# A change to a kernel

A Trainium2 kernel in raw Bass. Each change is traced through the code before it is run; then its result is given, and at the end why.

## The inputs

The reference program's inputs, by name, type and shape:

~~~text
x: float32 [2, 2048, 512]
ctx_1024: float32 [2, 154, 512]
mask_Bx1xSxS2_ik1: int32 [2, 1, 2048, 154]
L0_attn_w_qkv: float32 [1536, 512]
L0_attn_b_qkv: float32 [1536]
L0_attn_w_o: float32 [512, 512]
L0_attn_b_o: float32 [512]
L0_xattn_W_q: float32 [512, 512]
L0_xattn_b_q: float32 [512]
L0_xattn_W_k: float32 [512, 512]
L0_xattn_b_k: float32 [512]
L0_xattn_W_v: float32 [512, 512]
L0_xattn_b_v: float32 [512]
L0_xattn_W_o: float32 [512, 512]
L0_xattn_b_o: float32 [512]
L0_ffn_W_r: float32 [512, 512]
L0_ffn_W_k: float32 [512, 512]
L0_ffn_W_v: float32 [512, 512]
L0_ffn_mu_r: float32 [512]
L0_ffn_mu_k: float32 [512]
~~~

## The kernel

This version passes the check below. Parts that the changes do not touch are left out, as marked.

~~~python
import numpy as np
import concourse.bass as bass
from concourse import mybir
from concourse.alu_op_type import AluOpType as ALU
F32 = mybir.dt.float32
F32R = mybir.dt.float32r
I32 = mybir.dt.int32
ACT = mybir.ActivationFunctionType
P = 128
B, S, D = 2, 2048, 512
KT = D // P
CTX = 154
HEADS, DK = 16, D // 16
HPG = P // DK
# ... lines 15 to 17 left out
GT = 256
TPG = GT // P
NG = B * S // GT
# ... lines 21 to 24 left out
EPS = 1e-5
# ... lines 26 to 34 left out
        self.up = (self.sem, step)
    def at(self, n, k=None):
        return self.sem, (n * self.per + (self.per if k is None else k)) * self.step
class Map:
    def __init__(self, nc):
        self.nc, self.at, self.end = nc, -(-nc.sbuf_base // 32) * 32, nc.sbuf_usable_end
# ... lines 41 to 60 left out
def three_pass(pe, out, sta, mov, first=True, last=True):
    pe.matmul(out, sta[0], mov[0], start=first, stop=False, skip_group_check=True)
    pe.matmul(out, sta[0], mov[1], start=False, stop=False, skip_group_check=True)
    return pe.matmul(out, sta[1], mov[0], start=False, stop=last, skip_group_check=True)
# ... lines 65 to 70 left out
def prologue(nc, io, mem, banks, weights, kv, m_in, xt, x_ring, place, fold_in):
# ... lines 72 to 93 left out
    for b in range(B):
        row = b * CTX
        while row < b * CTX + P:
            n, to = min(b * CTX + P - row, P - row % P), row - b * CTX
            placements.append((v_first[to:to + n, b, :], v_raw[row % P:row % P + n, row // P, :]))
            row += n
    for j in range(HPG):
        for b in range(B):
            row = b * CTX + P
            while row < (b + 1) * CTX:
                n, to = min((b + 1) * CTX - row, P - row % P), j * DK + row - b * CTX - P
# ... lines 105 to 108 left out
    with ExitStack() as ctx:
        flag = lambda name, per=1, step=1: Flag(nc, ctx, name, per, step)
# ... lines 111 to 127 left out
        def sp_program(sp):
            def load(j):
                if j >= RING:
                    sp.wait_ge(*split_lo.at(j - RING))
                    sp.wait_ge(*summed.at(j - RING))
                sp.dma_start(x_in[j % RING][:], io["x_rows"][j * P:(j + 1) * P, :]).then_inc(*x_here[j % RING].up)
            for j in range(RING):
                load(j)
            sp.dma_start(ctx_t[:], wide("ctx_cols")).then_inc(*ctx_in.up)
            sp.dma_start(w_v[:], wide("cross_wv")).then_inc(*wv_in.up)
            sp.dma_start(w_k[:], wide("cross_wk")).then_inc(*wk_in.up)
            sp.dma_start(bv_row[:], io["rows"][3:4, :].broadcast_to([P, D])).then_inc(*bv_in.up)
            sp.dma_start(col_sb[:], io["cols"]).then_inc(*cols_in.up)
            for j in range(RING, 5 * RING):
                load(j)
            sp.wait_ge(*v_sum.at(0))
            sp.wait_ge(*zeroed.at(0))
            for dst, src in placements:
                sp.dma_start(dst, src).then_inc(*placed.up)
            for j in range(5 * RING, TILES):
                load(j)
            sp.wait_ge(*gram_mm.at(TILES - 1))
            sp.wait_ge(*split_lo.at(TILES - 1))
            sp.wait_ge(*summed.at(TILES - 1))
            sp.dma_start(xt_in[:], wide("x_cols")[:, :, 0:GT]).then_inc(*xt_here.up)
            sp.wait_ge(*placed.at(0))
        def act_program(act):
# ... lines 155 to 160 left out
            def weight_high(i):
                raw, hi, _ = weights[early[i]]
                act.wait_ge(*w_here[early[i]].at(0))
                act.activation(hi[:], raw[:], ACT.Copy).then_inc(*w_high.up)
            def take_sums(b):
                act.wait_ge(*gram_mm.at((b + 1) * HALF - 1))
                for i in range(1, KT, 2):
                    c0 = min(i * P, D - 2 * P)
                    act.activation(g[b][:, i, c0:D], gram[b][i][:, c0:D], ACT.Copy).then_inc(*g_act.up)
# ... lines 170 to 174 left out
            for r, name in enumerate(("self_bk", "self_bv", "self_bo")):
                act.dma_start(f[name][:], io["rows"][r:r + 1, :].broadcast_to([P, D])).then_inc(*fold_in.up)
# ... lines 177 to 198 left out
        def dve_program(dve):
            def low(*tiles):
                for j in tiles:
# ... lines 202 to 205 left out
                    dve.tensor_tensor(x_lo[i][:], x_in[i][:], f32(x_hi[i][:]), ALU.subtract).then_inc(*split_lo.up)
            def weight_low(i):
                raw, hi, lo = weights[early[i]]
                dve.wait_ge(*w_high.at(i))
                dve.tensor_tensor(lo[:], raw[:], f32(hi[:]), ALU.subtract).then_inc(*w_low.up)
            def take_sums(b):
                dve.wait_ge(*gram_mm.at((b + 1) * HALF - 1))
                for i in range(0, KT, 2):
                    c0 = min(i * P, D - 2 * P)
                    dve.tensor_copy(g[b][:, i, c0:D], gram[b][i][:, c0:D]).then_inc(*g_dve.up)
# ... lines 216 to 222 left out
            def take_t(*parts):
                for i in parts:
                    dve.wait_ge(*t_mm.at(0, i + 1))
                    dve.scalar_tensor_tensor(t[0][:, i, :], f["self_bv"][:], f["s_col"][:, 0, i:i + 1], t_bank[i][:],
                                             ALU.mult, ALU.add).then_inc(*t_ok.up)
            low(0, 1, 2, 3, 4, 5, 6, 7)
            dve.wait_ge(*bv_in.at(0))
            for r, (r0, rn) in enumerate(rows_of):
                dve.wait_ge(*v_mm.at(0, r + 1))
                dve.tensor_tensor(v_raw[0:rn, r, :], gram[1][r][0:rn, :], bv_row[0:rn, :],
                                  ALU.add).then_inc(*v_sum.up)
# ... lines 234 to 246 left out
            dve.tensor_scalar(s_part[:], f["self_bv"][:], float(S) / P, None, ALU.mult).then_inc(*s_part_ok.up)
            for k in range(KT):
                dve.wait_ge(*s_part_ok.at(0, k + 1))
                dve.scalar_tensor_tensor(s_part[:], f["self_wv"][:, k, :], f["s_col"][:, 0, k:k + 1], s_part[:],
                                         ALU.mult, ALU.add).then_inc(*s_part_ok.up)
# ... lines 252 to 259 left out
            for q in range(KT):
                dve.wait_ge(*u_ok.at(0, q + 1))
                if q == 0:
                    dve.tensor_scalar(c_part[:], u0[:, q, :], col_sb[:, q:q + 1], None, ALU.mult).then_inc(*c_part_ok.up)
                else:
                    dve.wait_ge(*c_part_ok.at(0, q))
                    dve.scalar_tensor_tensor(c_part[:], u0[:, q, :], col_sb[:, q:q + 1], c_part[:],
                                             ALU.mult, ALU.add).then_inc(*c_part_ok.up)
            take_sums(1)
            dve.wait_ge(*xt_high.at(0))
            dve.tensor_tensor(xt_lo[:], xt_in[:], f32(xt_hi[:]), ALU.subtract).then_inc(*xt_low.up)
            for i in range(KT):
                dve.wait_ge(*m_out.at(0, i + 1))
                dve.tensor_tensor(t[0][:, i, i * P:(i + 1) * P], t[0][:, i, i * P:(i + 1) * P], ident[:],
                                  ALU.add).then_inc(*m_eye.up)
                dve.wait_ge(*m_high.at(0, i + 1))
                dve.tensor_tensor(m_lo[:, i, :], t[0][:, i, :], f32(m_hi[:, i, :]), ALU.subtract).then_inc(*m_low.up)
            take_mirror(1)
            dve.wait_ge(*c_mm.at(0))
            dve.tensor_tensor(c_row[:], c_bank[:], f["self_bo"][:], ALU.add).then_inc(*c_ok.up)
        def pool_program(pool):
# ... lines 281 to 285 left out
            def add(j):
# ... lines 287 to 290 left out
                pool.tensor_tensor(x_sum[:, b, :], x_sum[:, b, :], x_in[j % RING][:], ALU.add).then_inc(*summed.up)
# ... lines 292 to 304 left out
        def pe_program(pe):
            def sums(*tiles):
                for j in tiles:
# ... lines 308 to 311 left out
                    for r in range(KT):
                        c0 = min(r * P, D - 2 * P)
                        cols = slice(r * P, (r + 1) * P)
# ... lines 315 to 363 left out
            for q in range(KT):
                cols = slice(q * P, (q + 1) * P)
# ... lines 366 to 390 left out
def main_tiles(mem):
# ... lines 392 to 399 left out
    tile["prob_t"] = mem.place("prob_t", [P, HPG + 1, GT])
    tile["ot_hi"], tile["ot_lo"] = mem.pair("o_t", [P, HG, GT])
    for i in range(2):
        tile[f"x2_{i}"] = mem.place(f"x2_{i}", [P, TPG, D])
    tile["x2t"] = mem.place("x2_t", [P, KT, 1 + GT])
    tile["diff"] = mem.place("diff", [P, KT, GT])
    tile["gate"] = mem.place("gate_then_y", [P, TPG, D])
    for g in "kr":
        tile["mix_" + g] = mem.raw_pair("mix_" + g, [P, KT, GT])
    relu = mem.shared("relu", [P, KT, GT])
    ka_hi = mem.place("k_act_hi", [P, KT, GT], F32R)
    square = mem.shared("square", [P, KT, GT])
    tile["k_act"] = relu, square, ka_hi, mem.place("k_act_lo", [P, KT, GT], F32R)
    return tile
def layers(nc, io, mem, tile, psum, weights, kv, m_in, xt, park, fold, out):
# ... lines 415 to 428 left out
    d0, d1 = (x[:] for x in psum[3:5])
    LAST = NG - 1
    rest_t, value = rv_bank[:, 0:GT], rv_bank[:, GT:2 * GT]
    live = lambda n: 0 <= n < NG
    batch = lambda n: n // GPB
    halves = lambda bank: bank[:].rearrange("p (k n) -> p k n", k=2)
    by_k = lambda bank: bank[:].rearrange("p (k n) -> p k n", k=KT)
    with ExitStack() as ctx:
        x1, prob, rest, x2 = ([tile[f"{x}{i}"] for i in range(2)] for x in ("x1_", "prob", "rest", "x2_"))
        q, pt, ot_hi, ot_lo, x2t, diff = (tile[x] for x in ("q", "prob_t", "ot_hi", "ot_lo", "x2t", "diff"))
        mixed, mix = ({g: tile["mix_" + g][part] for g in "kr"} for part in (0, slice(1, 3)))
        relu, square, ka_hi, ka_lo = tile["k_act"]
        gate = y3 = tile["gate"]
        mask_in = mem.place("mask_in", [P, TPG, CTX], I32)
        mask_add = [mem.place(f"mask_add{i}", [P, TPG, CTX]) for i in range(2)]
        norm = {k: (mem.place(f"stats_{k}", [P, TPG, 6]), mem.place(f"moments_{k}", [P, TPG, 2]),
                    mem.place(f"var_{k}", [P, TPG]), mem.place(f"rstd_{k}", [P, TPG])) for k in (1, 2, 3)}
        neg_half = mem.place("neg_half", [P, TPG])
        minus_one = mem.place("minus_one", [P, HPG])
        row_min, row_sum, row_inv = (mem.place(x, [P, 2, TPG, HPG]) for x in ("row_min", "row_sum", "row_inv"))
        two = {"y": (d1, d0), "x1": (d1, d0), "q": (d0, d1), "o": (d1, d0), "x2": (d0, d1), "k": (d0, d1), "r": (d1, d0),
# ... lines 450 to 456 stand in the diff
        setup = flag("constants", 4)
        w_here, w_hi_ok, w_lo_ok, bo_here = flag("wv_here", 1, 16), flag("wv_hi"), flag("wv_lo"), flag("bo_here", 1, 16)
        ft_mm, ft_ok = flag("fold_t_mm", KT), flag("fold_t_ok", KT)
        fs_part, fc_part = flag("fold_s_part", 1 + KT), flag("fold_c_part", KT)
        c_parked, m_parked = flag("c_parked", 1, 16), flag("m_parked", 1, 16)
        fkv_mm, fkv_ok = flag("fold_kv_mm"), flag("fold_kv_ok", 2 * KT)
        fu_mm, fu_ok, fc_mm, fc_ok = flag("fold_u_mm", KT), flag("fold_u_ok", KT), flag("fold_c_mm"), flag("fold_c_ok")
        fm_mm, fm_out, fm_eye = (flag(x, KT) for x in ("fold_m_mm", "fold_m_out", "fold_m_eye"))
# ... lines 465 to 467 left out
        y_mm, y_sum = flag("y_mm", TPG), flag("y_sum", TPG)
        ln_stat, ln_mom, ln_ok = ({k: flag(f"{x}{k}", TPG) for k in (1, 2, 3)} for x in ("stat", "mom", "ln"))
        ln_var, ln_rstd = ({k: flag(f"{x}{k}") for k in (1, 2, 3)} for x in ("var", "rstd"))
        tr1_mm, x1t_hi_ok, x1t_lo_ok, x1_bo = flag("tr1_mm", TPG), flag("x1t_hi", TPG), flag("x1t_lo", TPG), flag("x1_bo")
        q_mm, q_out = flag("q_mm", 2), flag("q_out", 2)
        mask_here, mask_ok = flag("mask_here", 1, 16), flag("mask_ok")
        s_mm = flag("s_mm", HG)
        s_min, p_exp, p_inv, p_norm, t_mm, t_out = (
            flag(x, UNITS) for x in ("s_min", "p_exp", "p_inv", "p_norm", "t_mm", "t_out"))
        rest_mm, rest_out, pv_mm, ot_hi_ok, ot_lo_ok = (
            flag(x, HG) for x in ("rest_mm", "rest_out", "pv_mm", "ot_hi", "ot_lo"))
        o_mm, o_sum = flag("o_mm", TPG), flag("o_sum", TPG)
        tr2_mm, x2t_out, carried, diff_ok = flag("tr2_mm", TPG), flag("x2t_out", TPG), flag("carried"), flag("diff_ok")
        mix_ok, mix_hi, mix_lo = ({g: flag(x + g) for g in "kr"} for x in ("mixed_ok_", "mix_hi_", "mix_lo_"))
# ... lines 482 to 487 stand in the diff
                    sp.wait_ge(*mask_ok.at(n - 1))
                sp.dma_start(mask_in[:], io["mask"][n * GT:(n + 1) * GT, :]
                             .rearrange("(t p) c -> p t c", p=P)).then_inc(*mask_here.up)
            def load_x(n):
                sp.wait_ge(*q_mm.at(n - 1))
                sp.dma_start(x_in[:], x_cols[:, :, n * GT:(n + 1) * GT]).then_inc(*x_here.up)
            def load_batch(b):
                sp.wait_ge(*c_parked.at(0))
                sp.wait_ge(*m_parked.at(0))
                sp.wait_ge(*y_mm.at(b * GPB - 1))
                sp.dma_start(m_raw[:], m_park.rearrange("p (k n) -> p k n", k=KT)).then_inc(*m_here.up)
                sp.wait_ge(*y_sum.at(b * GPB - 1))
                sp.dma_start(c_row[:], c_park).then_inc(*c_here.up)
            def store(n):
                sp.wait_ge(*ln_ok[3].at(n))
                sp.dma_start(out[n * GT:(n + 1) * GT, :].rearrange("(t p) d -> p t d", p=P),
                             y3[:]).then_inc(*out_kept.up)
            load_mask(0)
            sp.dma_start(bo_row[:], io["rows"][4:5, :].broadcast_to([P, D])).then_inc(*bo_here.up)
            for n in range(-1, NG + 3):
                a, e = n + 1, n - 2
# ... lines 509 to 515 stand in the diff
                if live(a + 1):
                    load_mask(a + 1)
                    load_x(a + 1)
                if n == 1:
                    sp.wait_ge(*fm_eye.at(0))
                    sp.dma_start(m_park.rearrange("p (k n) -> p k n", k=KT), t1[:]).then_inc(*m_parked.up)
# ... lines 522 to 528 stand in the diff
                act.activation(w["ffn_wv"][0][:], raw["ffn_wv"][:], ACT.Copy).then_inc(*w_hi_ok.up)
            def take_u(*parts):
                for k in parts:
                    act.wait_ge(*fu_mm.at(0, k + 1))
                    act.activation(u1[:, k, :], (d1, d0)[k % 2][:], ACT.Copy).then_inc(*fu_ok.up)
            def take_m(i):
                act.wait_ge(*fm_mm.at(0, i + 1))
                act.activation(t1[:, i, :], m_bank[i], ACT.Copy).then_inc(*fm_out.up)
            def x_high(n):
                act.wait_ge(*x_here.at(n - 1))
                act.activation(xt_hi[:], x_in[:], ACT.Copy).then_inc(*x_hi_ok.up)
            def x1t_high(n, t):
                act.wait_ge(*tr1_mm.at(n, t + 1))
                act.activation(xt_hi[:, :, t * P:(t + 1) * P], by_k(bank("x1", n, t)), ACT.Copy).then_inc(*x1t_hi_ok.up)
            def take_q(n, h):
# ... lines 544 to 546 left out
                for i in range(2):
                    g = 2 * h + i
                    m = act.activation(q[:, g, :], bank("q", n, h)[:, i * GT:(i + 1) * GT], ACT.Identity, bias=bq[:, g:g + 1])
                m.then_inc(*q_out.up)
            def exponentials(n, g, t):
                buf = g % 2
                act.wait_ge(*s_min.at(n, g * TPG + t + 1))
                for h in range(HPG):
                    keys = prob[buf][:, t, h * CTX:(h + 1) * CTX]
                    m = act.activation(keys, keys, ACT.Exp, bias=row_min[:, buf, t, h:h + 1], scale=-1.0,
                                       accum_out=row_sum[:, buf, t, h:h + 1])
                m.then_inc(*p_exp.up)
            def take_turned(n, g, t):
                act.wait_ge(*t_mm.at(n, g * TPG + t + 1))
# ... lines 561 to 572 left out
            def k_relu_half(n, h):
                kt2 = slice(2 * h, 2 * h + 2)
# ... lines 575 to 577 left out
                elif h == 0:
                    act.wait_ge(*m_parked.at(0))
                act.activation(relu[:, kt2, :], halves(bank("k", n, h)), ACT.Relu).then_inc(*k_relu.up)
            def k_high(n, h):
                kt2 = slice(2 * h, 2 * h + 2)
                act.wait_ge(*k_sq.at(n, h + 1))
                act.activation(ka_hi[:, kt2, :], square[:, kt2, :], ACT.Copy).then_inc(*ka_hi_ok.up)
            def r_gate(n, t):
                act.wait_ge(*r_mm.at(n, t + 1))
                if n:
                    act.wait_ge(*out_kept.at(n - 1))
                act.activation(gate[:, t, :], bank("r", n, t)[:], ACT.Tanh, scale=0.5).then_inc(*r_out.up)
            def turned_x2(n, t):
                act.wait_ge(*tr2_mm.at(n, t + 1))
                act.wait_ge(*carried.at(n))
                act.activation(x2t[:, :, 1 + t * P:1 + (t + 1) * P], by_k(bank("x2", n, t)),
                               ACT.Copy).then_inc(*x2t_out.up)
# ... lines 595 to 691 left out
            r_gate(LAST - 2, 0)
# ... lines 693 to 697 left out
            r_gate(LAST - 2, 1)
# ... lines 699 to 701 left out
            o_high(LAST, 2)
            take_turned(LAST, 3, 0)
            mix_high(LAST - 1, "k")
            take_turned(LAST, 3, 1)
            take_rest(LAST, 3)
            k_relu_half(LAST - 1, 0)
            o_high(LAST, 3)
            k_high(LAST - 1, 0)
# ... lines 710 to 719 stand in the diff
                k_relu_half(LAST, h)
                k_high(LAST, h)
            for t in range(TPG):
                r_gate(LAST, t)
        def dve_program(dve):
            def weight_low():
                dve.wait_ge(*w_hi_ok.at(0))
                dve.tensor_tensor(w["ffn_wv"][1][:], raw["ffn_wv"][:], f32(w["ffn_wv"][0][:]),
                                  ALU.subtract).then_inc(*w_lo_ok.up)
            def take_t():
                for i in range(KT):
                    dve.wait_ge(*ft_mm.at(0, i + 1))
                    dve.scalar_tensor_tensor(t1[:, i, :], fold["self_bv"][:], s_col[:, 1, i:i + 1], s_bank[:, i, :],
                                             ALU.mult, ALU.add).then_inc(*ft_ok.up)
            def sum_weights():
                dve.tensor_scalar(s_part[:], fold["self_bv"][:], float(S) / P, None, ALU.mult).then_inc(*fs_part.up)
                for k in range(KT):
                    dve.wait_ge(*fs_part.at(0, k + 1))
                    dve.scalar_tensor_tensor(s_part[:], fold["self_wv"][:, k, :], s_col[:, 1, k:k + 1], s_part[:],
                                             ALU.mult, ALU.add).then_inc(*fs_part.up)
            def take_kv():
                dve.wait_ge(*fkv_mm.at(0))
                for k, r, c in head_blocks():
                    dve.tensor_copy(kv_t1[r, k, r], d0[r, c]).then_inc(*fkv_ok.up)
            def bias_u():
                for k in range(KT):
                    dve.wait_ge(*fu_ok.at(0, k + 1))
                    if k == 0:
                        dve.tensor_scalar(c_part[:], u1[:, k, :], col_sb[:, k:k + 1], None, ALU.mult).then_inc(*fc_part.up)
                    else:
                        dve.wait_ge(*fc_part.at(0, k))
                        dve.scalar_tensor_tensor(c_part[:], u1[:, k, :], col_sb[:, k:k + 1], c_part[:],
                                                 ALU.mult, ALU.add).then_inc(*fc_part.up)
            def take_c():
                dve.wait_ge(*fc_mm.at(0))
                dve.tensor_tensor(fold["c_row"][:], d1[:], fold["self_bo"][:], ALU.add).then_inc(*fc_ok.up)
            def add_one():
                for i in range(KT):
                    cols = slice(i * P, (i + 1) * P)
                    dve.wait_ge(*fm_out.at(0, i + 1))
                    dve.tensor_tensor(t1[:, i, cols], t1[:, i, cols], ident[:], ALU.add).then_inc(*fm_eye.up)
            def make_mask(n):
                dve.wait_ge(*mask_here.at(n))
                dve.tensor_scalar(mask_add[n % 2][:], mask_in[:], 0.0, NEG, ALU.is_equal, ALU.mult).then_inc(*mask_ok.up)
            def moments(key, n, t, rows):
                st, mo, var, _ = norm[key]
                dve.bn_stats(st[:, t, :], rows[:, t, :]).then_inc(*ln_stat[key].up)
                dve.wait_ge(*ln_stat[key].at(n, t + 1))
                dve.bn_aggr(mo[:, t, :], st[:, t, :]).then_inc(*ln_mom[key].up)
                if t == TPG - 1:
                    dve.wait_ge(*ln_mom[key].at(n))
                    if n:
                        dve.wait_ge(*ln_rstd[key].at(n - 1))
                    dve.tensor_scalar(var[:], mo[:, :, 1], EPS, None, ALU.add).then_inc(*ln_var[key].up)
            def normalise(key, n, rows):
                _, mo, _, rs = norm[key]
                dve.wait_ge(*ln_rstd[key].at(n))
                for t in range(TPG):
                    dve.tensor_scalar(rows[:, t, :], rows[:, t, :], mo[:, t, 0:1], rs[:, t:t + 1],
                                      ALU.subtract, ALU.mult).then_inc(*ln_ok[key].up)
            def y_finish(n, t):
                rows = x1[n % 2]
# ... lines 782 to 784 left out
                dve.tensor_tensor(rows[:, t, :], bank("y", n, t)[:], c_row[:], ALU.add).then_inc(*y_sum.up)
                dve.wait_ge(*y_sum.at(n, t + 1))
                moments(1, n, t, rows)
            def x1t_low(n, t):
                cols = slice(t * P, (t + 1) * P)
                dve.wait_ge(*x1t_hi_ok.at(n, t + 1))
                dve.tensor_tensor(xt_lo[:, :, cols], by_k(bank("x1", n, t)), f32(xt_hi[:, :, cols]),
                                  ALU.subtract).then_inc(*x1t_lo_ok.up)
# ... lines 793 to 802 left out
            def o_low(n, g):
                dve.wait_ge(*ot_hi_ok.at(n, g + 1))
                dve.tensor_tensor(ot_lo[:, g, :], value, f32(ot_hi[:, g, :]), ALU.subtract).then_inc(*ot_lo_ok.up)
            def o_finish(n, t):
                rows = x2[n % 2]
                dve.wait_ge(*o_mm.at(n, t + 1))
                dve.wait_ge(*x1_bo.at(n))
                dve.tensor_tensor(rows[:, t, :], bank("o", n, t)[:], x1[n % 2][:, t, :], ALU.add).then_inc(*o_sum.up)
                dve.wait_ge(*o_sum.at(n, t + 1))
                moments(2, n, t, rows)
            def carry(n):
                first, last = x2t[:, :, 0:1], x2t[:, :, GT:GT + 1]
# ... lines 815 to 817 left out
                if n % GPB == 0:
                    dve.memset(first, 0.0).then_inc(*carried.up)
                else:
                    dve.tensor_copy(first, last).then_inc(*carried.up)
            def difference(n):
                dve.wait_ge(*x2t_out.at(n))
                dve.wait_ge(*carried.at(n))
                dve.tensor_tensor(diff[:], x2t[:, :, 1:1 + GT], x2t[:, :, 0:GT], ALU.subtract).then_inc(*diff_ok.up)
            def blend(n, g):
                c0 = {"k": 5 * KT, "r": 4 * KT}[g]
                dve.wait_ge(*diff_ok.at(n))
                if n == 0 and g == "r":
                    dve.wait_ge(*c_parked.at(0))
                elif n:
                    dve.wait_ge(*{"k": k_mm, "r": r_mm}[g].at(n - 1))
                for k in range(KT):
                    m = dve.scalar_tensor_tensor(mixed[g][:, k, :], diff[:, k, :], col_sb[:, c0 + k:c0 + k + 1],
                                                 x2t[:, k, 0:GT], ALU.mult, ALU.add)
                m.then_inc(*mix_ok[g].up)
            def k_mix_low(n):
                dve.wait_ge(*mix_hi["k"].at(n))
                dve.tensor_tensor(mix["k"][1][:], mixed["k"][:], f32(mix["k"][0][:]),
                                  ALU.subtract).then_inc(*mix_lo["k"].up)
            def k_square(n, h):
                kt2 = slice(2 * h, 2 * h + 2)
                dve.wait_ge(*k_relu.at(n, h + 1))
                dve.scalar_tensor_tensor(square[:, kt2, :], halves(bank("k", n, h)), 0.0, relu[:, kt2, :],
                                         ALU.max, ALU.mult).then_inc(*k_sq.up)
            def k_low(n, h):
                kt2 = slice(2 * h, 2 * h + 2)
                dve.wait_ge(*ka_hi_ok.at(n, h + 1))
                dve.tensor_tensor(ka_lo[:, kt2, :], square[:, kt2, :], f32(ka_hi[:, kt2, :]),
                                  ALU.subtract).then_inc(*ka_lo_ok.up)
            def v_finish(n, t):
                dve.wait_ge(*r_out.at(n, t + 1))
                dve.wait_ge(*v_mm.at(n, t + 1))
                dve.scalar_tensor_tensor(y3[:, t, :], gate[:, t, :], 1.0, bank("v", n, t)[:], ALU.add,
                                         ALU.mult).then_inc(*v_out.up)
                dve.wait_ge(*v_out.at(n, t + 1))
                dve.scalar_tensor_tensor(y3[:, t, :], y3[:, t, :], 0.5, x2[n % 2][:, t, :], ALU.mult,
# ... lines 858 to 863 stand in the diff
            for n in range(-1, LAST):
                a, f, e = n + 1, n - 1, n - 2
                if live(e - 1):
                    v_finish(e - 1, 1)
                if live(f):
                    o_low(f, 3)
                if live(e):
                    k_square(e, 0)
# ... lines 872 to 875 left out
                if live(e):
                    k_low(e, 0)
# ... lines 878 to 883 left out
                if live(e - 1):
                    normalise(3, e - 1, y3)
# ... lines 886 to 888 left out
                if live(f):
                    normalise(2, f, x2[f % 2])
# ... lines 891 to 899 left out
                normalise(1, a, x1[a % 2])
# ... lines 901 to 908 left out
                if live(f):
                    blend(f, "r")
# ... lines 911 to 921 left out
                if live(e):
                    k_low(e, 1)
# ... lines 924 to 929 left out
                if a == GPB - 1:
                    dve.wait_ge(*m_hi_ok.at(0))
                    dve.tensor_tensor(m_lo[:], m_raw[:], f32(m_hi[:]), ALU.subtract).then_inc(*m_lo_ok.up)
# ... lines 933 to 936 left out
                if live(e):
                    v_finish(e, 0)
            v_finish(LAST - 3, 1)
            o_low(LAST - 1, 3)
            k_square(LAST - 2, 0)
            masked_min(LAST, 1, 0)
            k_low(LAST - 2, 0)
            masked_min(LAST, 1, 1)
            normalise(3, LAST - 3, y3)
            for t in range(TPG):
# ... lines 947 to 949 left out
            normalise(2, LAST - 1, x2[(LAST - 1) % 2])
            k_square(LAST - 2, 1)
            masked_min(LAST, 2, 1)
            k_low(LAST - 2, 1)
# ... lines 954 to 957 left out
            blend(LAST - 1, "k")
            v_finish(LAST - 2, 0)
            o_low(LAST, 2)
            k_mix_low(LAST - 1)
            blend(LAST - 1, "r")
            carry(LAST)
            v_finish(LAST - 2, 1)
            k_square(LAST - 1, 0)
            o_low(LAST, 3)
            k_low(LAST - 1, 0)
            normalise(3, LAST - 2, y3)
            k_square(LAST - 1, 1)
            k_low(LAST - 1, 1)
            for t in range(TPG):
                o_finish(LAST, t)
# ... lines 973 to 990 stand in the diff
                pool.tensor_tensor(xt_lo[:], x_in[:], f32(xt_hi[:]), ALU.subtract).then_inc(*x_lo_ok.up)
            def scale(key, n):
                _, _, var, rs = norm[key]
                pool.wait_ge(*ln_var[key].at(n))
                if n:
                    pool.wait_ge(*ln_ok[key].at(n - 1))
                pool.tensor_tensor(rs[:], var[:], neg_half[:], ALU.pow).then_inc(*ln_rstd[key].up)
            def weigh(n, g, t):
                buf, u = g % 2, g * TPG + t
# ... lines 1000 to 1003 left out
                pool.tensor_tensor(row_inv[:, buf, t, :], row_sum[:, buf, t, :], minus_one[:],
                                   ALU.pow).then_inc(*p_inv.up)
# ... lines 1006 to 1008 left out
                pool.tensor_tensor(after, keys[:, :, P:CTX], inv.broadcast_to([P, HPG, CTX - P]), ALU.mult)
                pool.tensor_tensor(keys[:, :, 0:P], keys[:, :, 0:P], inv.broadcast_to([P, HPG, P]),
                                   ALU.mult).then_inc(*p_norm.up)
            def r_mix_low(n):
                pool.wait_ge(*mix_hi["r"].at(n))
                pool.tensor_tensor(mix["r"][1][:], mixed["r"][:], f32(mix["r"][0][:]),
                                   ALU.subtract).then_inc(*mix_lo["r"].up)
            def add_bias(n):
                rows = x1[n % 2]
# ... lines 1018 to 1023 stand in the diff
            pool.memset(neg_half[:], -0.5).then_inc(*setup.up)
            pool.wait_ge(*setup.at(0))
            pool.wait_ge(*bo_here.at(0))
            for n in range(-1, LAST):
                a, f, e = n + 1, n - 1, n - 2
                if live(e - 1):
                    scale(3, e - 1)
                if a:
# ... lines 1032 to 1035 left out
                if live(f):
                    scale(2, f)
                if live(n):
                    weigh(n, 2, 0)
                scale(1, a)
                if live(n):
                    weigh(n, 2, 1)
                if live(f):
                    r_mix_low(f)
# ... lines 1045 to 1048 left out
                weigh(a, 0, 0)
                weigh(a, 0, 1)
            scale(3, LAST - 3)
            for t in range(TPG):
                weigh(LAST, 1, t)
            scale(2, LAST - 1)
            for g in (2, 3):
                for t in range(TPG):
                    weigh(LAST, g, t)
# ... lines 1058 to 1066 stand in the diff
                for k in range(KT):
                    m = three_pass(pe, to[:], (sta[0][:, k, cols], sta[1][:, k, cols]),
                                   (mov[0][:, k, :], mov[1][:, k, :]), first=(k == 0), last=(k == KT - 1))
                return m
            def column_product(to, weight, mov, h):
                for i in range(2):
                    cols = slice((2 * h + i) * P, (2 * h + i + 1) * P)
                    for k in range(KT):
                        m = three_pass(pe, to[:, i * GT:(i + 1) * GT], (weight[0][:, k, cols], weight[1][:, k, cols]),
                                       (mov[0][:, k, :], mov[1][:, k, :]), first=(k == 0), last=(k == KT - 1))
                return m
            def turn(to, rows, t):
                for k in range(KT):
                    m = pe.transpose(to[:, k * P:(k + 1) * P], rows[:, t, k * P:(k + 1) * P], ident[:])
                return m
            def fold_t(*parts):
                for i in parts:
# ... lines 1084 to 1087 left out
            def fold_kv():
# ... lines 1089 to 1091 left out
                for c in range(KT):
                    cols = slice(c * P, (c + 1) * P)
                    for k in range(KT):
                        pe.matmul(d0[:, cols], t1[:, k, cols], fold["self_wk"][:, k, cols], start=(k == 0), stop=False)
                    m = pe.matmul(d0[:, cols], s_part[:, cols], fold["self_bk"][:, cols], start=False, stop=True)
                m.then_inc(*fkv_mm.up)
            def fold_u(*parts):
                for c in parts:
# ... lines 1100 to 1102 left out
                    elif c >= 2:
                        pe.wait_ge(*fu_ok.at(0, c - 1))
                    pe.matmul((d1, d0)[c % 2][:], kv_t1[:, c, :], fold["self_wo"][:, c, :],
# ... lines 1106 to 1110 left out
            def fold_m(i):
                if i < 2:
                    pe.wait_ge(*q_out.at(1, i + 1))
                elif i == 2:
# ... lines 1115 to 1121 left out
            def y_product(n, t):
# ... lines 1123 to 1131 left out
                row_product(bank("y", n, t), (xt_hi, xt_lo), (m_hi, m_lo), t).then_inc(*y_mm.up)
            def x1_turn(n, t):
                pe.wait_ge(*ln_ok[1].at(n, t + 1))
                if t == 0 and n >= 2:
                    pe.wait_ge(*x2t_out.at(n - 2, 2))
                elif n == 1:
                    pe.wait_ge(*fc_ok.at(0))
                if t == 1 and n >= 3:
                    pe.wait_ge(*r_out.at(n - 3, 2))
                elif t == 1 and n == 2:
                    pe.wait_ge(*x2t_out.at(0, 1))
                turn(bank("x1", n, t), x1[n % 2], t).then_inc(*tr1_mm.up)
            def q_product(n, h):
# ... lines 1145 to 1147 left out
                column_product(bank("q", n, h), w["cross_wq"], (xt_hi, xt_lo), h).then_inc(*q_mm.up)
            def scores(n, g):
                pe.wait_ge(*q_out.at(n, g // 2 + 1))
                if n + g:
                    pe.wait_ge(*s_min.at(n, g * TPG))
                else:
                    pe.wait_ge(*ft_ok.at(0))
                for t in range(TPG):
                    for h in range(HPG):
                        rows, b = slice(h * DK, (h + 1) * DK), batch(n)
# ... lines 1158 to 1174 left out
            def values(n, g):
                pe.wait_ge(*t_out.at(n, (g + 1) * TPG))
# ... lines 1177 to 1181 left out
                for h in range(HPG):
                    cols = slice((g * HPG + h) * DK, (g * HPG + h + 1) * DK)
# ... lines 1184 to 1186 left out
            def o_product(n, t):
# ... lines 1188 to 1191 left out
                elif t == 0 and n >= 2:
                    pe.wait_ge(*v_out.at(n - 2, 2))
                elif t == 0 and n:
                    pe.wait_ge(*q_out.at(n + 1, 2))
                elif n:
# ... lines 1197 to 1199 left out
                row_product(bank("o", n, t), (ot_hi, ot_lo), w["cross_wo"], t).then_inc(*o_mm.up)
            def x2_turn(n, t):
                pe.wait_ge(*ln_ok[2].at(n, t + 1))
                if n == LAST:
                    pe.wait_ge(*s_min.at(n))
                elif t == 0 and n == LAST - 1:
                    pe.wait_ge(*k_sq.at(n - 1, 2))
                elif t == 0:
                    pe.wait_ge(*y_sum.at(n + 2, 2))
                elif n:
                    pe.wait_ge(*r_out.at(n - 1, 1))
                else:
                    pe.wait_ge(*fm_out.at(0, 3))
                turn(bank("x2", n, t), x2[n % 2], t).then_inc(*tr2_mm.up)
            def k_product(n, h):
# ... lines 1215 to 1217 left out
                elif h == 0:
                    pe.wait_ge(*fm_out.at(0, 4))
                elif h == 1 and n >= LAST - 1:
                    pe.wait_ge(*v_out.at(n - 1, 2))
                elif h == 1 and n == LAST - 2:
                    pe.wait_ge(*o_sum.at(n + 1, 1))
                elif h == 1:
                    pe.wait_ge(*x1t_lo_ok.at(n + 3, 1))
                column_product(bank("k", n, h), w["ffn_wk"], mix["k"], h).then_inc(*k_mm.up)
            def r_product(n, t):
                if t == 0:
                    pe.wait_ge(*mix_lo["r"].at(n))
                if n == LAST:
                    pe.wait_ge(*r_out.at(n - 1, t + 1))
                elif n == LAST - 1:
                    pe.wait_ge(*s_min.at(LAST))
                elif t == 0 and n == LAST - 2:
                    pe.wait_ge(*o_sum.at(n + 1, 2))
                elif t == 0:
                    pe.wait_ge(*y_sum.at(n + 3, 1))
                else:
                    pe.wait_ge(*x2t_out.at(n + 1, 1))
                row_product(bank("r", n, t), mix["r"], w["ffn_wr"], t).then_inc(*r_mm.up)
            def v_product(n, t):
# ... lines 1242 to 1250 stand in the diff
                elif t == 0:
                    pe.wait_ge(*x2t_out.at(n + 1, 2))
# ... lines 1253 to 1258 stand in the diff
                    k_product(e, 0)
                if n == 0:
                    fold_kv()
                if live(n):
                    scores(n, 1)
                    transposes(n, 0, 0)
                if n == 0:
                    fold_u(0, 1)
# ... lines 1267 to 1288 left out
                if live(e):
                    r_product(e, 0)
# ... lines 1291 to 1296 left out
                if live(e):
                    r_product(e, 1)
# ... lines 1299 to 1326 left out
                if live(e):
                    v_product(e, 0)
# ... lines 1329 to 1332 left out
                if live(e):
                    v_product(e, 1)
# ... lines 1335 to 1347 left out
            r_product(LAST - 2, 0)
# ... lines 1349 to 1353 left out
            r_product(LAST - 2, 1)
            transposes(LAST, 2, 1)
            v_product(LAST - 2, 0)
            values(LAST, 2)
            transposes(LAST, 3, 0)
            v_product(LAST - 2, 1)
            transposes(LAST, 3, 1)
            k_product(LAST - 1, 0)
            values(LAST, 3)
            k_product(LAST - 1, 1)
# ... lines 1364 to 1379 stand in the diff
            dve_program(nc.vector)
            pool_program(nc.gpsimd)
            pe_program(nc.tensor)
def decoder_layer(nc, whole, io, out):
    from contextlib import ExitStack
    m_park = nc.dram_tensor("m_scratch", (P, KT * D), F32, kind="Internal").ap()
    c_park = nc.dram_tensor("c_scratch", (P, D), F32, kind="Internal").ap()
    mem = Map(nc)
    ident = mem.place("ident", [P, P])
    ones = mem.place("ones", [P, P])
    col_sb = mem.place("cols", [P, len(COLS) * KT])
    s_col = mem.place("s_col", [P, B, KT])
    kt = mem.place("kt", [P, KT, B * CTX])
    v_first = mem.place("v_first", [P, B, D])
    v_rest = mem.place("v_rest", [P, B, HG, P])
    c_row = mem.place("c_row", [P, D])
    bo_row = mem.place("cross_bo_row", [P, D])
    weights = {name: mem.raw_pair(name, [P, KT, D]) for name in ("cross_wq",) + LATE_WEIGHTS}
    ring_at = mem.at
    m = mem.raw_pair("m", [P, KT, D])
    xt = mem.raw_pair("xt", [P, KT, GT])
    main_at, mem.at = mem.at, ring_at
    x_ring = [(mem.place(f"x_rows{i}", [P, D]), *mem.pair(f"x_rows{i}", [P, D])) for i in range(RING)]
    assert mem.at <= main_at
    mem.at = main_at
# ... lines 1405 to 1408 left out
    square, row, narrow = [P, KT, D], [P, D], [P, KT, P]
    fold = {"self_wv": mem.over("o_t_hi", "self_wv", square), "self_wk": mem.over("x2_0", "self_wk", square),
            "self_wo": mem.over("ffn_wv_hi", "self_wo", square), "self_wq": mem.over("ffn_wv_lo", "self_wq", square),
            "self_bk": mem.over("x2_t", "self_bk", row), "self_bv": mem.over("x2_t", "self_bv", row, 2 * KB),
            "self_bo": mem.over("mix_r_hi", "self_bo", row), "c_part": mem.over("mix_r_hi", "c_part", row, 2 * KB),
            "c_row": mem.over("mix_r_lo", "c_row1", row), "s_part": mem.over("mix_r_lo", "s_part", row),
# ... lines 1415 to 1419 left out
    place = {"ctx_t": mem.over("x1_0", "ctx_t", [P, KT, B * CTX]), "cross_wk": mem.over("x1_0", "cross_wk", square, 5 * KB),
             "cross_wv": mem.over("x1_0", "cross_wv", square, 13 * KB), "bv_row": mem.over("x1_0", "bv_row", row, 21 * KB),
             "v_raw": mem.over("diff", "v_raw", [P, V_TILES, D]), "x_sum": mem.over("prob_t", "x_sum", [P, B, D]),
             "fold": fold}
    assert 5 * KB >= KT * B * CTX * 4 and mem.spots["x1_0"] + 23 * KB <= mem.spots["prob_t"]
    assert mem.spots["diff"] + V_TILES * D * 4 <= mem.spots["mix_k_hi"]
# ... lines 1426 to 1430 left out
    with ExitStack() as ctx:
        psum = [ctx.enter_context(nc.psum_tensor(name, shape, F32)) for name, shape in
# ... lines 1433 to 1435 left out
def kernel(**inputs):
# ... lines 1437 to 1445 left out
    cols = {"self_bq": b_q, "self_bv": b_v, "cross_bq": a["L0_xattn_b_q"], "cross_bk": a["L0_xattn_b_k"],
            "mu_r": a["L0_ffn_mu_r"], "mu_k": a["L0_ffn_mu_k"]}
    rows = {"self_bk": b_k, "self_bv_row": b_v, "self_bo": a["L0_attn_b_o"], "cross_bv": a["L0_xattn_b_v"],
# ... lines 1449 to 1468 left out
~~~

## The check

Each version is built for the chip and then run in the instruction-level simulator with its race detector on. The run must end, and the outputs must be finite and agree with the reference within bounds. A version can fail by a data race, a semaphore race, a deadlock, NaN or inf, wrong values, a read of memory that it has not written, or a refusal by the build. The simulator fills memory that was never written with NaN and refuses most reads of bytes that still belong to an earlier tile. The race detector takes semaphore waits and drains, with what follows from them, as order. Queue order serves between TensorE's matmuls and transposes, except in the row-tile case below; on another engine it does not order a compute instruction's write after an earlier compute instruction's read, whatever the distance. It also counts as data races, when nothing orders them, two engines on one PSUM bank and 32-partition quadrant, reads included; two matmuls from different row tiles of one tiling mode into one bank and quadrant; and two Pool instructions in which different Q7 cores both read or both write the same 16 partitions, the cores being counted from each operand's start partition. A wait on an engine's compute instruction covers its earlier compute instructions. Most reads of SBUF or PSUM bytes last written under another tensor's name are refused, padding included.

## Change 1, to the kernel above

~~~diff
--- before.py
+++ after.py
@@ -450,7 +450,7 @@
                "v": (d0, d1)}
         free = [s_bank[:, i, :] for i in range(HPG)]
         last = {("o", LAST): (d0, d1), ("x2", LAST - 1): (d1, d0), ("r", LAST - 2): (d0, d1), ("r", LAST - 1): free[0:2],
-                ("r", LAST): free[0:2], ("x2", LAST): free[2:4], ("v", LAST): free[2:4]}
+                ("r", LAST): free[0:2], ("x2", LAST): free[2:4]}
         bank = lambda kind, n, i: last.get((kind, n), two[kind])[i]
         m_bank = (d0, d1, d1, d0)
         flag = lambda name, per=1, step=1: Flag(nc, ctx, name, per, step)
@@ -482,6 +482,10 @@
         k_mm, k_relu, k_sq, ka_hi_ok, ka_lo_ok = (flag(x, 2) for x in ("k_mm", "k_relu", "k_sq", "ka_hi", "ka_lo"))
         r_mm, r_out, v_mm, v_out, v_sum = (flag(x, TPG) for x in ("r_mm", "r_out", "v_mm", "v_out", "v_sum"))
         out_kept = flag("out_kept", 1, 16)
+        parts = ((0, slice(0, D), free[2]), (1, slice(0, D // 2), free[3]), (1, slice(D // 2, D), d0))
+        end_mm, end_gated, end_sum, end_stat = (flag(x, len(parts)) for x in ("end_mm", "end_gated", "end_sum", "end_stat"))
+        end_mom, end_var, end_rstd, end_ok = (flag(x, TPG) for x in ("end_mom", "end_var", "end_rstd", "end_ok"))
+        end_kept = flag("end_kept", TPG, 16)
         def sp_program(sp):
             def load_mask(n):
                 if n:
@@ -509,7 +513,7 @@
                 if n == 1:
                     sp.wait_ge(*fc_ok.at(0))
                     sp.dma_start(c_park, fold["c_row"][:]).then_inc(*c_parked.up)
-                if live(e - 1):
+                if live(e - 1) and e - 1 < LAST:
                     store(e - 1)
                 if live(a) and a % GPB == GPB - 1 and a + 1 < NG:
                     load_batch(batch(a) + 1)
@@ -522,7 +526,12 @@
                     sp.wait_ge(*fm_mm.at(0))
                     sp.dma_start(raw["ffn_wv"][:], io["ffn_wv"].rearrange("(k p) n -> p k n", p=P)).then_inc(*w_here.up)
             sp.wait_ge(*bo_here.at(0))
-            sp.wait_ge(*out_kept.at(NG - 1))
+            for t in range(TPG):
+                row = LAST * GT + t * P
+                sp.wait_ge(*end_ok.at(0, t + 1))
+                sp.dma_start(out[row:row + P, :], y3[:, t, :]).then_inc(*end_kept.up)
+            sp.wait_ge(*out_kept.at(LAST - 1))
+            sp.wait_ge(*end_kept.at(0))
         def act_program(act):
             def weight_high():
                 act.wait_ge(*w_here.at(0))
@@ -710,10 +719,10 @@
             k_relu_half(LAST - 1, 1)
             k_high(LAST - 1, 1)
             mix_high(LAST - 1, "r")
-            for t in range(TPG):
-                r_gate(LAST - 1, t)
+            r_gate(LAST - 1, 0)
             for t in range(TPG):
                 turned_x2(LAST, t)
+            r_gate(LAST - 1, 1)
             for g in "kr":
                 mix_high(LAST, g)
             for h in range(2):
@@ -858,6 +867,32 @@
                                          ALU.add).then_inc(*v_sum.up)
                 dve.wait_ge(*v_sum.at(n, t + 1))
                 moments(3, n, t, y3)
+            def end_finish(i):
+                t, cols, to = parts[i]
+                st, mo, var, _ = norm[3]
+                dve.wait_ge(*r_out.at(LAST, t + 1))
+                dve.wait_ge(*end_mm.at(0, i + 1))
+                dve.scalar_tensor_tensor(y3[:, t, cols], gate[:, t, cols], 1.0, to[:, cols], ALU.add,
+                                         ALU.mult).then_inc(*end_gated.up)
+                dve.wait_ge(*end_gated.at(0, i + 1))
+                dve.scalar_tensor_tensor(y3[:, t, cols], y3[:, t, cols], 0.5, x2[LAST % 2][:, t, cols], ALU.mult,
+                                         ALU.add).then_inc(*end_sum.up)
+                dve.wait_ge(*end_sum.at(0, i + 1))
+                if i == 1:
+                    dve.wait_ge(*end_mom.at(0, 1))
+                dve.bn_stats(st[:, i // 2, :], y3[:, t, cols]).then_inc(*end_stat.up)
+                if i != 1:
+                    dve.wait_ge(*end_stat.at(0, i + 1))
+                    dve.bn_aggr(mo[:, t, :], st[:, 0, :] if t == 0 else st[:].rearrange("p t s -> p (t s)")).then_inc(
+                        *end_mom.up)
+                    dve.wait_ge(*end_mom.at(0, t + 1))
+                    dve.wait_ge(*ln_rstd[3].at(LAST - 1))
+                    dve.tensor_scalar(var[:, t:t + 1], mo[:, t, 1:2], EPS, None, ALU.add).then_inc(*end_var.up)
+            def end_normalise(t):
+                _, mo, _, rs = norm[3]
+                dve.wait_ge(*end_rstd.at(0, t + 1))
+                dve.tensor_scalar(y3[:, t, :], y3[:, t, :], mo[:, t, 0:1], rs[:, t:t + 1],
+                                  ALU.subtract, ALU.mult).then_inc(*end_ok.up)
             dve.wait_ge(*setup.at(0))
             make_mask(0)
             sum_weights()
@@ -973,18 +1008,18 @@
             normalise(2, LAST, x2[LAST % 2])
             difference(LAST)
             blend(LAST, "k")
-            v_finish(LAST - 1, 0)
+            blend(LAST, "r")
             k_mix_low(LAST)
-            v_finish(LAST - 1, 1)
-            blend(LAST, "r")
-            k_square(LAST, 0)
-            k_low(LAST, 0)
+            for t in range(TPG):
+                v_finish(LAST - 1, t)
             normalise(3, LAST - 1, y3)
-            k_square(LAST, 1)
-            k_low(LAST, 1)
+            for h in range(2):
+                k_square(LAST, h)
+                k_low(LAST, h)
+            for i in range(len(parts)):
+                end_finish(i)
             for t in range(TPG):
-                v_finish(LAST, t)
-            normalise(3, LAST, y3)
+                end_normalise(t)
         def pool_program(pool):
             def x_low(n):
                 pool.wait_ge(*x_hi_ok.at(n - 1))
@@ -1018,6 +1053,11 @@
                 pool.wait_ge(*tr1_mm.at(n))
                 pool.tensor_tensor(rows[:], rows[:], bo_row[:].unsqueeze(1).broadcast_to([P, TPG, D]),
                                    ALU.add).then_inc(*x1_bo.up)
+            def end_scale(t):
+                _, _, var, rs = norm[3]
+                pool.wait_ge(*end_var.at(0, t + 1))
+                pool.wait_ge(*ln_ok[3].at(LAST - 1))
+                pool.tensor_tensor(rs[:, t:t + 1], var[:, t:t + 1], neg_half[:, t:t + 1], ALU.pow).then_inc(*end_rstd.up)
             for t in rest:
                 pool.memset(t[:], 0.0).then_inc(*setup.up)
             pool.memset(minus_one[:], -1.0).then_inc(*setup.up)
@@ -1058,9 +1098,10 @@
             scale(3, LAST - 2)
             r_mix_low(LAST - 1)
             scale(2, LAST)
+            r_mix_low(LAST)
             scale(3, LAST - 1)
-            r_mix_low(LAST)
-            scale(3, LAST)
+            for t in range(TPG):
+                end_scale(t)
         def pe_program(pe):
             def row_product(to, sta, mov, t):
                 cols = slice(t * P, (t + 1) * P)
@@ -1242,9 +1283,7 @@
                 if n + t == 0:
                     pe.wait_ge(*w_lo_ok.at(0))
                 pe.wait_ge(*ka_lo_ok.at(n))
-                if n == LAST:
-                    pe.wait_ge(*x2t_out.at(n, t + 1))
-                elif n == LAST - 1:
+                if n == LAST - 1:
                     pe.wait_ge(*o_sum.at(LAST, t + 1))
                 elif n < LAST - 2:
                     pe.wait_ge(*q_out.at(n + 3, t + 1))
@@ -1253,6 +1292,16 @@
                 else:
                     pe.wait_ge(*r_out.at(n, 2))
                 row_product(bank("v", n, t), (ka_hi, ka_lo), w["ffn_wv"], t).then_inc(*v_mm.up)
+            def end_product():
+                pe.wait_ge(*ka_lo_ok.at(LAST))
+                pe.wait_ge(*x2t_out.at(LAST))
+                for t, cols, to in parts:
+                    rows = slice(t * P, (t + 1) * P)
+                    for k in range(KT):
+                        m = three_pass(pe, to[:, cols], (ka_hi[:, k, rows], ka_lo[:, k, rows]),
+                                       (w["ffn_wv"][0][:, k, cols], w["ffn_wv"][1][:, k, cols]),
+                                       first=(k == 0), last=(k == KT - 1))
+                    m.then_inc(*end_mm.up)
             for n in range(-1, LAST):
                 a, f, e = n + 1, n - 1, n - 2
                 if live(e):
@@ -1364,16 +1413,16 @@
             o_product(LAST, 0)
             o_product(LAST, 1)
             r_product(LAST - 1, 0)
-            r_product(LAST - 1, 1)
             x2_turn(LAST, 0)
             x2_turn(LAST, 1)
+            r_product(LAST - 1, 1)
             v_product(LAST - 1, 0)
             v_product(LAST - 1, 1)
             for h in range(2):
                 k_product(LAST, h)
-            for product in (r_product, v_product):
-                for t in range(TPG):
-                    product(LAST, t)
+            for t in range(TPG):
+                r_product(LAST, t)
+            end_product()
         with nc.Block():
             sp_program(nc.sync)
             act_program(nc.scalar)
~~~

### Trace

1. Hunks in order.
- H1: drops `("v", LAST)` from `last`.
- H2: adds `parts` (free[2], free[3], d0), flags `end_mm/gated/sum/stat` (per 3), `end_mom/var/rstd/ok` (per 2), `end_kept` (per 2, step 16).
- H3: SP skips `store(LAST)`.
- H4: SP stores y3[:, t, :] per tile, waits on `out_kept`, `end_kept`.
- H5: ACT moves `r_gate(LAST-1, 1)` after `turned_x2(LAST, t)`.
- H6: DVE `end_finish`, `end_normalise`: y3/gate, x2[1], norm[3], the parts banks.
- H7: DVE tail reordered; `v_finish(LAST)`, `normalise(3, LAST)` replaced.
- H8, H9: Pool `end_scale` replaces `scale(3, LAST)`; `r_mix_low(LAST)` moved up.
- H10: `v_product` loses the LAST branch.
- H11: PE `end_product`.
- H12: PE moves `r_product(LAST-1, 1)`, calls `end_product`.
NG = 16, LAST = 15, TPG = 2, KT = 4.

2. H1, H10. No call asks for `bank("v", 15, ·)` any more. The removed wait `x2t_out.at(n, t+1)` returns as `x2t_out.at(LAST)` = 32 in `end_product`, which covers ACT's reads of free[2:4] in both `turned_x2(15, t)`.

3. Semaphore count. Nine are added. Flags visible in `layers` number under 100; the Trainium skill, "Trainium Kernel Development and Optimization", gives 256 per core. How many the builder has left after the prologue is not printed.

4. H3, H4. The loop `range(-1, NG+3)` has n = 18 giving e-1 = 15, now skipped; stores 0..14 bring `out_kept` to 240 = `at(14)`. Tile t waits `end_ok` ≥ t+1, rows 3840..3967 and 3968..4095. Two DMAs share `end_kept`; can a partial count be mistaken? The Trainium skill, "DMA: Bandwidth & Descriptors", warns that only the full count says all landed. The single wait is `at(0)` = 2·16 = 32, the full total.

5. H5, H12 ordering, for a cycle. PE: o(15,0/1), r(14,0), x2_turn(15,0/1), r(14,1), v(14,0/1), k(15,h), r(15,t), end_product. ACT: r_gate(14,0), turned_x2(15,·), r_gate(14,1), mix_high(15,k/r), k_relu/k_high, r_gate(15,t). DVE: normalise(2,15), difference, blend k, blend r, k_mix_low, v_finish(14,·), normalise(3,14), k_square/k_low, end. Pool: scale(2,15), r_mix_low(15), scale(3,14), end_scale.
- r_gate(14,0) needs `r_mm` 29 and `out_kept.at(13)`, from normalise(3,13) earlier.
- x2_turn needs `ln_ok[2]`, from normalise(2,15) after scale(2,15).
- blend(15,"r") needs `r_mm.at(14)` = 30, from r(14,1), which waits only `s_min.at(LAST)`.
- r_mix_low(15) needs `mix_hi["r"].at(15)`: ACT after r_gate(14,1) (r_mm 30) and blend r. Reachable.
- v_finish(14,t) needs `r_out` 29, 30 and `v_mm`; v_product(14) waits `ka_lo_ok.at(14)`, `o_sum`, both earlier.
- scale(3,14) needs `ln_var[3].at(14)` from v_finish(14,1), independent of Pool's later work.
- k_product(15,1) waits `v_out.at(14,2)`, issued before k_square on DVE.
- r_gate(15,t) needs `out_kept.at(14)`; store(14) follows normalise(3,14), placed before k_square.
No cycle appears in the printed waits. Increments of `r_mm`, `r_out`, `mix_ok`, `v_out` keep their order per producer. The waits of `mix_high`, `k_relu_half` and the head of `k_product` are left out.

6. Moved blend(15,"r") writes `mixed["r"]`. Earlier readers include mix_high(14,"r"), r_mix_low(14) and, since the raw and lo tiles of `raw_pair` share their bytes, PE's r(14,0) and r(14,1). `r_mm` 30 follows r(14,0), which waited `mix_lo["r"].at(14)`, itself after `mix_hi["r"].at(14)`. The hi and lo writes for 15 follow blend r, hence follow PE's reads in r(14,1). r(15,t) overwrites free[t] after `r_out.at(14, t+1)`, which matches the moved gate.

7. end_product banks. Part 0: free[2], 512 fp32, one bank. Part 1: free[3][:, 0:256]. Part 2: d0[:, 256:512]. Each part opens with `start=True` at k = 0 in a bank of its own. Who last used d0? k(15,0), read by k_relu (ACT) and k_square(15,0) (DVE). `ka_lo_ok.at(15)` = 32 comes from k_low(15,1), later on DVE than k_square(15,0), which waited `k_relu.at(15,1)`. Both reads are covered. While DVE reads free[2], PE writes free[3], then d0; ACT's r_gate reads free[0:2]. With s_bank[:, i, :] 512 wide, as `r_product` uses it, all are distinct banks. float32r moving slices have 256 columns, the width `column_product` uses with GT; `end_mm` counts 1, 2, 3.

8. end_finish, gate/y3. Each part waits `r_out.at(15, t+1)` (31, 32, 32) and `end_mm` i+1. One PSUM input per instruction. The gate write follows `out_kept.at(14)`. x2[1] was normalised earlier on DVE; `end_mm` follows x2_turn's `ln_ok[2]` waits. Parts 1 and 2 touch disjoint columns of y3[:, 1, :].

9. Stats slots: i // 2 gives 0, 0, 1.
- i = 0 writes st[:,0]; last read by bn_aggr of moments(3,14,0). Chain: `ln_mom[3].at(14)` waited on DVE in moments. Ordered. bn_aggr waits `end_stat` 1, writes mo[:,0]. Was normalise(3,14)'s read of mo finished? It incremented `ln_ok[3]`, store(14) waited it, r_gate waited `out_kept.at(14)`, DVE waited `r_out` 31. Closed by that chain.
- i = 1 rewrites st[:,0] after `end_mom.at(0,1)`, the explicit guard against the aggregate of i = 0.
- i = 2 writes st[:,1], waits `end_stat` 3, aggregates 12 values, both written in this tail. The view `p t s -> p (t s)` is contiguous. Two halves of 256 columns combine to the mean and variance over 512 if bn_aggr accepts several records; the Trainium skill does not say, and the printed passing code aggregates only one. mo[:,1] is written, `end_mom` reaches 2, waited at `at(0,2)`.
- var[:, t] is written after `ln_rstd[3].at(14)` = 15, which scale(3,14) supplies.

10. end_scale. It waits `end_var` t+1 and `ln_ok[3].at(14)` = 30, so rs is rewritten after normalise(3,14) read it. All operands are SBUF, start at partition 0, so each core keeps its partitions. rs[:,0:1] and rs[:,1:2] are disjoint; the earlier Pool write in scale(3,14) is ordered through `ln_rstd` and `end_var`.

11. end_normalise(t) waits `end_rstd` t+1, which follows `end_var`, `end_mom`, `end_stat`, so bn_stats' reads of y3 and the mo write precede it. For t = 1, `end_stat` 3 covers part 1's read too. `end_ok` counts 1, 2 and releases the stores; every output row of group 15 is written.

12. Weighing. No race, cycle or unwritten read follows from the printed lines. The riskiest new access is the matmul into d0[:, 256:512], closed by `pe.wait_ge(*ka_lo_ok.at(LAST))`; next is the reuse of st[:,0], closed by `end_mom.at(0, 1)`. Open points are the two-record bn_aggr, the semaphore budget and the unprinted waits. The version is forecast to pass.

Verdict before the run: it passes the check (chance of passing: 82 in 100).

### Result

The version passed the check.

## Why change 1 passed

A near version failed with a data race:

~~~text
PsumBankConflict: PSUM bank conflict (core 0): DVE READ(scores) and the earlier PE WRITE(scores) both use PSUM bank 3, partitions 0-31, and nothing orders them: the earlier instruction is PE instruction #5548 and engine DVE is only synchronized with PE instructions through #5536.
Prior Instruction I-12866 :  PE Matmult out=[dt.float32@scores_set+1792:[[2048, 128], [1, 256]]] in=[dt.float32r@ffn_wv_hi_70_set+1792:[[2048, 128], [1, 256]], dt.float32r@k_act_lo_115_set+896:[[1024, 128], [1, 128]]] start_tensor_calc=False stop_tensor_calc=True tile_size=(128, 128) tile_position=(0, 0)  update:S[end_mm]++1
[cut]
~~~

From that version to this one:

~~~diff
--- before.py
+++ after.py
@@ -451,5 +451,5 @@
         free = [s_bank[:, i, :] for i in range(HPG)]
         last = {("o", LAST): (d0, d1), ("x2", LAST - 1): (d1, d0), ("r", LAST - 2): (d0, d1), ("r", LAST - 1): free[0:2],
-                ("r", LAST): free[0:2], ("x2", LAST): free[2:4], ("v", LAST): free[2:4]}
+                ("r", LAST): free[0:2], ("x2", LAST): free[2:4]}
         bank = lambda kind, n, i: last.get((kind, n), two[kind])[i]
         m_bank = (d0, d1, d1, d0)
@@ -483,5 +483,5 @@
         r_mm, r_out, v_mm, v_out, v_sum = (flag(x, TPG) for x in ("r_mm", "r_out", "v_mm", "v_out", "v_sum"))
         out_kept = flag("out_kept", 1, 16)
-        parts = ((0, slice(0, D)), (1, slice(0, D // 2)), (1, slice(D // 2, D)))
+        parts = ((0, slice(0, D), free[2]), (1, slice(0, D // 2), free[3]), (1, slice(D // 2, D), d0))
         end_mm, end_gated, end_sum, end_stat = (flag(x, len(parts)) for x in ("end_mm", "end_gated", "end_sum", "end_stat"))
         end_mom, end_var, end_rstd, end_ok = (flag(x, TPG) for x in ("end_mom", "end_var", "end_rstd", "end_ok"))
@@ -869,9 +869,9 @@
                 moments(3, n, t, y3)
             def end_finish(i):
-                t, cols = parts[i]
+                t, cols, to = parts[i]
                 st, mo, var, _ = norm[3]
                 dve.wait_ge(*r_out.at(LAST, t + 1))
                 dve.wait_ge(*end_mm.at(0, i + 1))
-                dve.scalar_tensor_tensor(y3[:, t, cols], gate[:, t, cols], 1.0, bank("v", LAST, t)[:, cols], ALU.add,
+                dve.scalar_tensor_tensor(y3[:, t, cols], gate[:, t, cols], 1.0, to[:, cols], ALU.add,
                                          ALU.mult).then_inc(*end_gated.up)
                 dve.wait_ge(*end_gated.at(0, i + 1))
@@ -1296,8 +1296,8 @@
                 pe.wait_ge(*ka_lo_ok.at(LAST))
                 pe.wait_ge(*x2t_out.at(LAST))
-                for t, cols in parts:
+                for t, cols, to in parts:
                     rows = slice(t * P, (t + 1) * P)
                     for k in range(KT):
-                        m = three_pass(pe, bank("v", LAST, t)[:, cols], (ka_hi[:, k, rows], ka_lo[:, k, rows]),
+                        m = three_pass(pe, to[:, cols], (ka_hi[:, k, rows], ka_lo[:, k, rows]),
                                        (w["ffn_wv"][0][:, k, cols], w["ffn_wv"][1][:, k, cols]),
                                        first=(k == 0), last=(k == KT - 1))
~~~

The fragile place is tile t = 1 of the last group. It is computed as two column halves, so DVE reads the first half while PE still writes the second. The third field of `parts` keeps this right: the halves go to `free[3]` and `d0`, separate banks.

In the near version both halves used `bank("v", LAST, t)`, which is `free[3]` under `("v", LAST): free[2:4]`. The message names the last matmul of part 2:
- The output offset is 1792 = 3·512 + 256, 256 columns wide.
- The stationary operand is `k_act_lo` at 896 = 3·256 + 128.
- It updates `end_mm`.

DVE is synchronized through #5536, twelve PE instructions before #5548, matching one part's 4·3 matmuls. The DVE read is likely the first `scalar_tensor_tensor` of `end_finish(1)`, whose only direct wait on PE is for `end_mm` to reach 2.

The rule, from the message and from the Trainium skill, "PSUM — Partial Sum Buffer": two engines on one bank and quadrant conflict even on disjoint columns.

Both instructions remain in the passing version, now addressed through `to[:, cols]`, so part 2 lands in `d0`. `pe.wait_ge(*ka_lo_ok.at(LAST))` orders that write after the reads of `d0` by `k_relu_half` and `k_square`, and `end_finish(2)` reads `d0` after `end_mm` reaches 3. On the chip: not run.

The trace in hindsight. Step 7 decided it: each part has "a bank of its own", and `ka_lo_ok.at(LAST)` = 32 frees `d0`. Step 12 named that wait but not the bank split, which is what the near version lacked.

One false statement, in step 7: "moving slices have 256 columns". Part 0 uses `slice(0, D)`, 512 columns; parts 1 and 2 have 256.

Steps 5 and 6 rested on the left-out waits of `mix_high`, `k_relu_half` and `k_product`. Step 7 inferred the width of `s_bank`; the message's row of 2048 = 4·512 agrees.

The pass settles, for the build and simulator only, the semaphore budget, the two-record `bn_aggr` and those unprinted waits.

To carry over. When a matmul output is split into column parts so that VectorE can read one part while TensorE writes the next, check that each part sits in its own PSUM bank, since disjoint columns of one bank and quadrant still conflict. Then check that a wait orders the write into the borrowed bank after its last readers.
